# A change to a kernel

A Trainium2 kernel in raw Bass. Each change is traced through the code before it is run; then its result is given, and at the end why.

## The inputs

The reference program's inputs, by name, type and shape:

~~~text
x: float32 [3125, 64]
src: int32 [50000]
dst: int32 [50000]
edge_attr_64: float32 [50000, 64]
edge_type_8: int32 [50000]
edge_weight: float32 [50000]
L0_gnn_W1: float32 [128, 192]
L0_gnn_b1: float32 [128]
L0_gnn_W2: float32 [128, 384]
L0_gnn_b2: float32 [128]
L0_gnn_W3: float32 [64, 384]
L0_gnn_b3: float32 [64]
L1_gnn_W1: float32 [8, 64, 64]
L1_gnn_root1: float32 [64, 64]
L1_gnn_b1: float32 [64]
L1_gnn_W2: float32 [8, 64, 64]
L1_gnn_root2: float32 [64, 64]
L1_gnn_b2: float32 [64]
L2_gnn_W1: float32 [64, 64]
L2_gnn_b1: float32 [64]
L2_gnn_W2: float32 [64, 64]
L2_gnn_b2: float32 [64]
L3_gnn_W1_msg: float32 [128, 64]
L3_gnn_b1_msg: float32 [64]
L3_gnn_W1_app: float32 [128, 64]
L3_gnn_b1_app: float32 [64]
L3_gnn_W2_msg: float32 [128, 64]
L3_gnn_b2_msg: float32 [64]
L3_gnn_W2_app: float32 [128, 64]
L3_gnn_b2_app: float32 [64]
~~~

## The kernel

This version passes the check below. Parts that the changes do not touch are left out, as marked.

~~~python
from contextlib import ExitStack
import concourse.bass as bass
from concourse import mybir
FP32 = mybir.dt.float32
BF16 = mybir.dt.bfloat16
I32 = mybir.dt.int32
ALU = mybir.AluOpType
ACT = mybir.ActivationFunctionType
AX = mybir.AxisListType
P = 128
NODES = 3125
EDGES = 50000
F = 64
HID = 128
TYPES = 8
LN_EPS = 1e-5
SLOPE = 0.01
NB = -(-NODES // P)
FULLB = NODES // P
LASTN = NODES - FULLB * P
ROWS = NB * P
COLS = EDGES // P
TAIL = EDGES - COLS * P
EC = COLS + 1
SENT = NB * P
GRP = 8
RING = 4
TILES = -(-((EDGES + NB * (P - 1)) // P + 1) // (GRP * RING)) * GRP * RING
ITERS = TILES // (GRP * RING)
GPP = TILES // GRP
SLOTS = TILES * P
TILES_D = TILES + -(-(SLOTS - EDGES) // P)
META = 4
REC = META + F
SCOL = 15
SSTEPS = COLS // (2 * SCOL)
assert SSTEPS * 2 * SCOL == COLS
DCOL = 16
DSTEPS = TILES // (2 * DCOL)
assert DSTEPS * 2 * DCOL == TILES
MCH = 8
MT = TILES // MCH
PST = 10
PATCHES = -(-(TILES + NB * (NB - 1)) // (2 * PST)) * 2 * PST
PSTEPS = PATCHES // PST
PIN = 2 * PST
POUT = [2 * PST, PST]
PBANKS = 5
CBANKS = 2
CSETS = [GPP, PSTEPS - GPP]
assert CSETS[0] % 2 == CSETS[1] % 2 == 0 and CSETS[1] == GPP - 2
PH = PATCHES // 2
TK = 4
TQ = TILES // TK
BANK = 512
NG = 5
GB = NB // NG
assert NG * GB == NB
PASSES = (
# ... lines 60 to 62 left out
NPASS = len(PASSES)
GATHERS = [n for n, q in enumerate(PASSES) if not q.get("dense")]
DENSE = [n for n, q in enumerate(PASSES) if q.get("dense")]
ND = 6
CHB = 5
NCH = NB // CHB
TB = 5
PROJ = {
# ... lines 71 to 87 left out
def gnn_kernel(nc, a, out):
    ctx = ExitStack()
    with ctx:
        def sb(name, shape, dt=FP32):
            return ctx.enter_context(nc.sbuf_tensor(name, shape, dt))
        def sem(name):
            return ctx.enter_context(nc.semaphore(name))
        def dram(name, shape, dt=FP32):
            return nc.dram_tensor(name, shape, dt, kind="Internal").ap()
# ... lines 97 to 118 left out
        flat_sel = sel_ring[:, :, :, :].rearrange("p s g c -> p (s g c)")
# ... lines 120 to 124 left out
        big = sb("big", [P, NCH * CHB * P])
# ... lines 126 to 151 left out
        AEQ = (NB + 1) * TILES // 2
# ... lines 153 to 164 left out
        p_src, p_loc, p_keep = (area[:, o + n * PATCHES:o + (n + 1) * PATCHES] for n in range(3))
# ... lines 166 to 170 left out
        def nodes(name, d):
            return sb(name, [P, NB, d])
        x = nodes("x", F)
        xf = nodes("xf", HID)
        agg = nodes("agg", HID)
        h1 = area[:, 0:NB * HID].rearrange("p (b d) -> p b d", b=NB)
        hop = area[:, NB * HID:2 * NB * HID].rearrange("p (b d) -> p b d", b=NB)
        part = area[:, 2 * NB * HID:3 * NB * HID].rearrange("p (b d) -> p b d", b=NB)
        t64 = nodes("t64", F)
        r64 = nodes("r64", F)
        h64 = nodes("h64", F)
        def slots_of(t, n):
            return t[:, 0:n * P].rearrange("p (j c) -> p j c", j=n)
        flat_agg = agg[:, :, :].rearrange("p b d -> p (b d)")
        flat_xf = xf[:, :, :].rearrange("p b d -> p (b d)")
        flat_t64 = t64[:, :, :].rearrange("p b d -> p (b d)")
        to_rings = [slots_of(big[:, :], PIN), slots_of(flat_agg, PIN)]
        from_rings = [slots_of(flat_sel, PIN), slots_of(flat_xf, PIN)]
        patch_rings = [slots_of(flat_agg, POUT[0]), slots_of(flat_t64, POUT[1])]
        SUB = [range(0, 3), range(3, CHB)]
        turned_ring = area[:, 0:2 * 3 * P].rearrange("p (u c) -> p u c", u=2)
        xT = sb("xT", [P, 3, GB * P])
        mean = sb("mean", [P, NB])
        var = sb("var", [P, NB])
        std = sb("std", [P, NB])
        rstd = sb("rstd", [P, NB])
        cnt = sb("cnt", [P, NB])
        has = sb("has", [P, NB])
# ... lines 199 to 216 left out
        ps = ctx.enter_context(nc.psum_tensor("ps", [P, 8 * BANK], FP32))
# ... lines 218 to 222 left out
        sp_steps = sem("sp_steps")
# ... lines 224 to 254 left out
        chosen_read = sem("chosen_read")
        patches_ready = sem("patches_ready")
        to_near = sem("to_near")
        to_ready = sem("to_ready")
        from_made = sem("from_made")
        from_ready = sem("from_ready")
        patch_made = sem("patch_made")
        patch_summed = sem("patch_summed")
        ring_cleared = sem("ring_cleared")
        patch_stored = [[sem(f"patch_stored{k}_{j}") for j in range(POUT[k])] for k in range(2)]
        adj_in = [sem(f"adj_in{j}") for j in range(NCH)]
        adj_used = sem("adj_used")
        hop_in = sem("hop_in")
        table_stored = sem("table_stored")
        table_made = sem("table_made")
        acc_zeroed = sem("acc_zeroed")
        idx_ready = sem("idx_ready")
        gathered = [sem(f"gathered{k}") for k in range(RING)]
        sel_ready = sem("sel_ready")
# ... lines 274 to 290 left out
        def index_of(q):
            return row_typed if q.get("typed") else row_src
        edge_table = records_d.rearrange("(p t) r -> p t r", p=P)
        slot_table = records_s.rearrange("(p t) r -> p t r", p=P)
        FCOL = NB * F // REC
        filler = h64[:, :, :].rearrange("p b d -> p (b d)")[:, 0:FCOL * REC].rearrange("p (c r) -> p c r", r=REC)
        def fill_parts(n):
            return [(c, min(FCOL, n - c)) for c in range(0, n, FCOL)]
        S_USED = [16 * (SCOL * SSTEPS + 1), 16 * SCOL * SSTEPS]
        D_USED = [u + 16 * DCOL * DSTEPS for u in S_USED]
        N_EDGE_LOADS, N_WEIGHTS = 8, 29
        block = ctx.enter_context(nc.Block())
        @block.sync
        def _(sp):
# ... lines 305 to 310 left out
            def fill(table, n, done):
                for c, m in fill_parts(n):
                    sp.dma_start(table[:, c:c + m, :], filler[:, 0:m, :]).then_inc(done, 16)
# ... lines 314 to 338 left out
            def clear(matrix, i, h, done):
                for c in range(2):
                    sp.dma_start(matrix[bass.ds(i * (2 * P) + h * P, P), c * ROWS // 2:(c + 1) * ROWS // 2], zero)\
                        .then_inc(done, 16)
            def load_attr(i, h, first=False):
                if not first:
                    sp.wait_ge(scattered[h], 16 * SCOL * i)
                sp.dma_start(rec_ring[:, h, 0:SCOL, META:REC],
                             attr[:, bass.ds(i * 2 * SCOL + h * SCOL, SCOL), :]).then_inc(attr_in[h], 16)
                clear(adj, i, h, cleared)
            for h in range(2):
# ... lines 350 to 359 left out
            def load_chunks(table, c0):
                for c in range(MCH):
                    if c0 + c >= 2:
                        sp.wait_ge(chunk_used, c0 + c - 1)
                    sp.dma_start(chunk[c % 2], table[:, c * MT:(c + 1) * MT, :]).then_inc(chunk_in[c % 2], 16)
            load_chunks(slot_table, 0)
            def load_records(i, h):
                sp.wait_ge(scattered[h], i * (16 * DCOL) + S_USED[h])
                sp.dma_start(rec_ring[:, h, :, :], slot_table[:, bass.ds(i * 2 * DCOL + h * DCOL, DCOL), :])\
                    .then_inc(attr_in[h], 16)
                clear(adj_n, i, h, cleared_n)
# ... lines 371 to 374 left out
            sp.wait_ge(scattered[1], D_USED[1])
            load_chunks(edge_table, MCH)
            sp.wait_ge(patches_ready, 1)
            sp.wait_ge(cleared, 16 * 4 * SSTEPS)
            def store_patches(k, matrix, i, c0):
                _, at = nc.values_load_multi_w_load_instructions(
                    place_i[0:1, bass.ds(i * (2 * PST) + c0, PST)], engines=[mybir.EngineType.SP], min_val=0,
                    max_val=NB * P * ROWS + 2 * PST * P, skip_runtime_bounds_check_because="made from block numbers")
                for j in range(PST):
                    slot = (c0 + j) % POUT[k]
                    sp.wait_ge(patch_summed, i * (2 * PST) + (k * PATCHES + c0 + j + 1))
                    sp.sem_inc(sp_steps, 1)
                    sp.dma_start(bass.AP(tensor=matrix.tensor, offset=at[j], ap=[[ROWS, P], [1, P]]),
                                 patch_rings[k][:, slot, :]).then_inc(patch_stored[k][slot], 16)
            def all_stored(k):
                for stored in patch_stored[k]:
                    sp.wait_ge(stored, 16 * (PATCHES // POUT[k]))
            with sp.Fori(0, PSTEPS // 2) as i:
                for h in range(2):
                    store_patches(0, adj, i, h * PST)
            all_stored(0)
            def load_matrix(n, matrix):
                with sp.Fori(0, NB) as b:
                    for j in range(NCH):
                        sp.wait_ge(adj_used, b * NCH + (NB * NCH * n + j + 1))
                        sp.dma_start(adj_ring[:, j, :], matrix[bass.ds(b * P, P), j * CHB * P:(j + 1) * CHB * P])\
                            .then_inc(adj_in[j], 16)
            for n in range(ND):
                load_matrix(n, adj)
            for g, n in enumerate(GATHERS):
# ... lines 405 to 419 left out
                if PASSES[n].get("attr"):
                    with sp.Fori(0, ITERS) as i:
                        for s in range(RING):
                            sp.wait_ge(summed, i * RING + (GPP * g + s + 1))
                            sp.dma_start(attr_ring[:, s, :, :],
                                         edge_table[:, bass.ds(i * (RING * GRP) + s * GRP, GRP), META:REC])\
                                .then_inc(att_loaded[s], 16)
            sp.wait_ge(table_made, len(GATHERS) + 1)
            sp.dma_start(out[0:FULLB * P, :].rearrange("(b p) f -> p b f", p=P), x[:, 0:FULLB, :]).then_inc(out_stored, 16)
            sp.dma_start(out[FULLB * P:NODES, :], x[0:LASTN, FULLB, :]).then_inc(out_stored, 16)
            sp.wait_ge(out_stored, 32)
        @block.gpsimd
        def _(pool):
# ... lines 433 to 435 left out
            def put(table, h, j):
                nc.gpsimd.indirect_dma_start(
                    out=table, out_offset=bass.IndirectOffsetOnAxis(ap=slot_ring[:, h, j:j + 1], axis=0),
                    in_=rec_ring[:, h, j, :], in_offset=None).then_inc(scattered[h], 16)
            pool.wait_ge(filled_s, 16 * len(fill_parts(TILES)))
            with pool.Fori(0, SSTEPS) as i:
                for h in range(2):
# ... lines 443 to 450 left out
            pool.wait_ge(ranked, 2)
            pool.wait_ge(filled_d, 16 * len(fill_parts(TILES_D)))
            a0 = [16 * (SSTEPS + 1), 16 * SSTEPS]
            with pool.Fori(0, DSTEPS) as i:
                for h in range(2):
# ... lines 456 to 458 left out
                    for j in range(DCOL):
                        put(records_d, h, j)
            nc.gpsimd.iota(p_iota_i, pattern=[[1, PATCHES]], base=0, channel_multiplier=0).then_inc(iota_made, 1)
            pool.wait_ge(iota_made, 5)
            nc.gpsimd.iota(p_iota_i, pattern=[[0, PSTEPS // 2], [P, 2 * PST]], base=NB * P * ROWS, channel_multiplier=0)\
# ... lines 464 to 484 left out
        def _(pe):
# ... lines 486 to 502 left out
            def choose(lhs):
                for m, t in enumerate(lhs):
                    for h in range(2):
                        for k in range(TK):
                            last = nc.tensor.matmul(ps[:, (2 * m + h) * BANK:(2 * m + h) * BANK + PH],
                                                    ones[0:TQ, :] if t is None else t[:, k, :],
                                                    member[:, k, h * PH:(h + 1) * PH], start=k == 0, stop=k + 1 == TK)
                last.then_inc(chosen, 1)
            choose([src_t, shift_t, loc_t, w_t])
            pe.wait_ge(chosen_read, 1)
            choose([tile_t, None])
            pe.wait_ge(patches_ready, 1)
            def patches(k, i, w, c0, bank0, banks, first=False):
                pe.wait_ge(to_ready, i * (w // PST) + (k * PSTEPS + c0 // PST + 1))
                pe.wait_ge(from_ready, i * (w // PST) + (k * PSTEPS + c0 // PST + 1))
                for j in range(PST):
                    if not (first and j < banks):
                        pe.wait_ge(patch_summed, i * w + (k * PATCHES + c0 + j + 1 - banks))
                    b0 = (bank0 + j % banks) * BANK
                    slot = (c0 + j) % PIN
                    nc.tensor.matmul(ps[:, b0:b0 + P], to_rings[k][:, slot, :], from_rings[k][:, slot, :],
                                     start=True, stop=True, skip_group_check=True).then_inc(patch_made, 1)
            patches(0, 0, 2 * PST, 0, 0, PBANKS, first=True)
            patches(0, 0, 2 * PST, PST, 0, PBANKS)
            with pe.Fori(1, PSTEPS // 2) as i:
                for h in range(2):
                    patches(0, i, 2 * PST, h * PST, 0, PBANKS)
            pe.wait_ge(patch_summed, PATCHES)
            pe.wait_ge(weights_in, 16 * N_WEIGHTS)
            def zero_acc(n):
                q = PASSES[n]
                banks = -(-NB * (HID if q.get("dense") else F) // BANK)
                for k in range(banks):
                    last = nc.tensor.matmul(ps[:, k * BANK:(k + 1) * BANK], zeros[:, 0:P], zeros[:, :],
                                            start=True, stop=False, skip_group_check=True)
                last.then_inc(acc_zeroed, 1)
                if n == 0:
                    for free, m in ((summed, RING), (adj_used, NCH), (ct_used, 2), (ct_ready, 2)):
                        nc.tensor.matmul(ps[:, 0:1], zeros[:, 0:P], zeros[:, 0:1],
                                         start=False, stop=False, skip_group_check=True).then_inc(free, m)
            def close_pass():
                nc.tensor.matmul(ps[:, 0:1], zeros[:, 0:P], zeros[:, 0:1],
                                 start=False, stop=False, skip_group_check=True).then_inc(acc_done, 1)
            def turned_pass(n, of):
                m = DENSE.index(n)
# ... lines 548 to 550 left out
                def turn(i, k, u):
                    j, sub = u // 2, SUB[u % 2]
                    before = (r0 + k) * 2 * NCH + u
                    if u % 2 == 0:
                        pe.wait_ge(adj_in[j], i * (16 * TB) + 16 * (NB * m + k + 1))
                    pe.wait_ge(ct_ready, i * (TB * 2 * NCH) + (before + 1))
                    pe.sem_inc(pe_steps, 1)
                    for q, c in enumerate(sub):
                        last = nc.tensor.transpose(ps[:, (TB + u % 2) * BANK + q * P:(TB + u % 2) * BANK + (q + 1) * P],
                                                   adj_ring[:, j, c * P:(c + 1) * P], ident[:, :])
                    last.then_inc(ct_turned, 1)
                def multiply(i, k, u):
                    j, sub = u // 2, SUB[u % 2]
                    if u == 0:
                        pe.wait_ge(row_saved, i * TB + (r0 + k + 1))
                    pe.wait_ge(ct_ready, i * (TB * 2 * NCH) + ((r0 + k) * 2 * NCH + u + 3))
                    for q, c in enumerate(sub):
                        last = nc.tensor.matmul(ps[:, k * BANK:k * BANK + P], turned_ring[:, u % 2, q * P:(q + 1) * P],
                                                of[:, j * CHB + c, :], start=u == 0 and q == 0,
                                                stop=u + 1 == 2 * NCH and q + 1 == len(sub), skip_group_check=True)
                    last.then_inc(ct_used, 1)
                    if u % 2:
                        pe.sem_inc(adj_used, 1)
# ... lines 574 to 598 left out
            def sum_group(n, i, s):
                q = PASSES[n]
                d = F
                g = GPP * GATHERS.index(n)
                _, at = nc.values_load_multi_w_load_instructions(
                    blk64[0:1, bass.ds(i * (RING * GRP) + s * GRP, GRP)], engines=[mybir.EngineType.PE],
                    min_val=0, max_val=(NB - 1) * d, skip_runtime_bounds_check_because="blocks are 0..24")
                if q.get("attr"):
                    l0 = GPP * (n - (NPASS - 2))
                    pe.wait_ge(att_relu, i * RING + (l0 + s + 1))
                else:
                    pe.wait_ge(gathered[s], i * (16 * GRP) + 16 * GRP * (ITERS * GATHERS.index(n) + 1))
                pe.wait_ge(sel_ready, i * RING + (g + s + 1))
                for j in range(GRP):
                    rhs = (relu_ring if q.get("attr") else msg_ring)[:, s, j * d:(j + 1) * d]
                    last = nc.tensor.matmul(ps[:, bass.ds(at[j], d)], sel_ring[:, s, j, :], rhs,
                                            start=False, stop=False, skip_group_check=True)
                last.then_inc(summed, 1)
            def turn_attr(l, i, s, first=False):
                n = NPASS - 2 + l
                pe.wait_ge(att_loaded[s], i * 16 + 16 * (ITERS * l + 1))
                if not first:
                    pe.wait_ge(att_ready, i * RING + (GPP * l + s))
                pe.sem_inc(pe_steps, 1)
                for j in range(GRP):
                    last = nc.tensor.transpose(ps[0:F, ATT0 + j * P:ATT0 + (j + 1) * P], attr_ring[:, s, j, :], ident[:, :])
                last.then_inc(att_turned, 1)
            def project_attr(l, i, s, first=False):
                pe.wait_ge(att_ready, i * RING + (GPP * l + s + 1))
                if not first:
                    pe.wait_ge(att_added, i * RING + (GPP * l + s))
                m0 = MSG0 + BANK * (s % 2)
                for j in range(GRP):
                    last = nc.tensor.matmul(ps[:, m0 + j * F:m0 + (j + 1) * F], attrT[:, j * P:(j + 1) * P],
                                            w_msge[l][:, :], start=True, stop=True, skip_group_check=True)
                last.then_inc(att_projected, 1)
            def run_pass(n):
# ... lines 636 to 638 left out
                if q.get("attr"):
                    l = n - (NPASS - 2)
                    turn_attr(l, 0, 0, first=(l == 0))
                    project_attr(l, 0, 0, first=(l == 0))
                    def steps(i, last=False):
                        for s in range(RING):
                            more = not (last and s == RING - 1)
                            ni, ns = (i, s + 1) if s + 1 < RING else (i + 1, 0)
                            if more:
                                turn_attr(l, ni, ns)
                            sum_group(n, i, s)
                            if more:
                                project_attr(l, ni, ns)
                    with pe.Fori(0, ITERS - 1) as i:
                        steps(i)
                    steps(ITERS - 1, last=True)
                else:
                    m = GATHERS.index(n)
                    def steps(i, last=False):
                        for s in range(RING):
                            if not (last and m == 1 and s >= RING - 2):
                                patches(1, i, RING * PST, (GPP * m + s) * PST, 4, CBANKS)
                            sum_group(n, i, s)
                    with pe.Fori(0, ITERS - 1) as i:
                        steps(i)
                    steps(ITERS - 1, last=True)
                close_pass()
            def project(name, inputs, weights, bias=None, weights2=None):
                q = PROJ[name]
                d = q["d"]
                pitch = 256 if d == 3 * F else d
                for g in range(NG):
                    m = q["index"] * NG + g
                    for k, (of, kd) in enumerate(zip(inputs, q["k"])):
# ... lines 673 to 680 left out
                        last.then_inc(turned, 1)
                    pe.wait_ge(turned_sb, q["tr0"] + (g + 1) * len(q["k"]))
                    if m:
                        pe.wait_ge(product_out, m)
# ... lines 685 to 696 left out
            def flat(t):
                return t[:, :, :].rearrange("p k n -> p (k n)")
# ... lines 699 to 732 left out
        def _(act):
            def make_records(i, h, waited, n=SCOL):
                c = bass.ds(i * (2 * SCOL) + h * SCOL, n)
                if waited is not None:
                    act.wait_ge(scattered[h], waited)
                for w, t in enumerate((src_i, dst_i, ew, typ_i)):
                    nc.scalar.copy(rec_ring[:, h, 0:n, w], t[:, c])
                nc.scalar.copy(slot_ring[:, h, 0:n], slot_i[0][:, c]).then_inc(slots_ready, 1)
# ... lines 741 to 748 left out
            act.wait_ge(patches_ready, 1)
            def select_to(k, i, w, c0, first=False):
                h = c0 // PST % 2
                if not first:
                    act.wait_ge(patch_made, i * w + (k * PATCHES + c0 - PST))
                for j in range(PST):
                    nc.scalar.activation(to_rings[k][:, h * PST + j, :], iota_f[:, :], ACT.Abs,
                                         bias=p_loc[:, bass.ds(i * w + (c0 + j), 1)]).then_inc(to_near, 1)
                act.wait_ge(to_near, i * w + (k * PATCHES + c0 + PST))
                t = to_rings[k][:, h * PST:(h + 1) * PST, :]
                nc.scalar.activation(t, t, ACT.Relu, bias=1.0, scale=-1.0).then_inc(to_ready, 1)
# ... lines 760 to 764 left out
            def count_pass(m):
                with act.Fori(0, CSETS[m] // 2) as i:
                    for h in range(2):
                        select_to(1, i, 2 * PST, (m * CSETS[0] + h) * PST)
            def turned_out(m):
                t0 = 2 * NCH * NB * m
                with act.Fori(0, NB) as b:
                    for u in range(2 * NCH):
                        act.wait_ge(ct_turned, b * (2 * NCH) + (t0 + u + 1))
                        act.wait_ge(ct_used, b * (2 * NCH) + (t0 + u + 1))
                        n = len(SUB[u % 2]) * P
                        nc.scalar.copy(turned_ring[:, u % 2, 0:n], ps[:, (TB + u % 2) * BANK:(TB + u % 2) * BANK + n]).then_inc(ct_ready, 1)
            def turn_out(name):
                q = PROJ[name]
                for g in range(NG):
                    for k, kd in enumerate(q["k"]):
                        t = q["tr0"] + g * len(q["k"]) + k
                        m = q["index"] * NG + g
                        act.wait_ge(turned, t + 1)
                        if m:
                            act.wait_ge(product, m)
                        nc.scalar.copy(xT[0:kd, k, :], ps[0:kd, TR0:TR0 + GB * P]).then_inc(turned_sb, 1)
            def make_std(n):
                act.wait_ge(var_made, n)
                nc.scalar.activation(std[:, :], var[:, :], ACT.Sqrt).then_inc(std_made, 1)
            def attr_out(l, i, s, first=False):
                act.wait_ge(att_turned, i * RING + (GPP * l + s + 1))
                if not first:
                    act.wait_ge(att_projected, i * RING + (GPP * l + s))
                nc.scalar.copy(attrT, ps[0:F, ATT0:ATT0 + GRP * P]).then_inc(att_ready, 1)
            def attr_pass(l):
                attr_out(l, 0, 0, first=(l == 0))
                def steps(i, last=False):
                    for s in range(RING):
                        act.wait_ge(att_added, i * RING + (GPP * l + s + 2))
                        nc.scalar.activation(relu_ring[:, s, :], relu_ring[:, s, :], ACT.Relu).then_inc(att_relu, 1)
                        if not (last and s == RING - 1):
                            ni, ns = (i, s + 1) if s + 1 < RING else (i + 1, 0)
                            attr_out(l, ni, ns)
                with act.Fori(0, ITERS - 1) as i:
                    steps(i)
                steps(ITERS - 1, last=True)
# ... lines 807 to 829 left out
        def _(dve):
            done = [0]
            def step(ins):
                ins.then_inc(dve_step, 1)
                done[0] += 1
                dve.wait_ge(dve_step, done[0])
# ... lines 836 to 858 left out
            def rank(k, n):
                eq = eq_all[:, 0:(NB + 1) * n].rearrange("p (b c) -> p b c", c=n)
                cum = cum_all[:, 0:(NB + 1) * n].rearrange("p (b c) -> p b c", c=n)
                with dve.Fori(0, NB + 1) as b:
                    v.tensor_scalar(eq[:, bass.ds(b, 1), :].rearrange("p a c -> p (a c)"), blk_f[:, 0:n],
                                    iota_f[:, bass.ds(b, 1)], None, ALU.is_equal).then_inc(dve_step, 1)
                    dve.wait_ge(dve_step, b + (done[0] + 1))
                    row = eq[:, bass.ds(b, 1), :].rearrange("p a c -> p (a c)")
# ... lines 867 to 887 left out
            def tile_blocks():
                step(v.memset(tblk[:, :], 0.0))
                for b in range(1, NB):
                    step(v.scalar_tensor_tensor(tblk[:, :], tile0_f[:, :], start[0:1, b:b + 1], tblk[:, :],
                                                ALU.is_ge, ALU.add))
                step(v.tensor_scalar(blk64[:, :], tblk[:, :], float(F), None, ALU.mult))
            def split_ids(ids, n=TILES):
                step(v.tensor_copy(low_i[:, 0:n], ids))
                step(v.tensor_scalar(blk_i[:, 0:n], low_i[:, 0:n], 7, None, ALU.logical_shift_right))
                step(v.tensor_scalar(low_i[:, 0:n], low_i[:, 0:n], P - 1, None, ALU.bitwise_and))
            def rows_of(to):
                v.scalar_tensor_tensor(to, low_i[:, :], float(NB), blk_i[:, :], ALU.mult, ALU.add)
            def place_of(to, ids):
                step(v.tensor_scalar(to, blk_i[:, :], float(NB - 1), float(-P), ALU.min, ALU.mult))
                step(v.tensor_tensor(to, ids, to, ALU.add))
# ... lines 903 to 938 left out
            v.engine_nop().then_inc(blocks_made, 1)
            def banks(m):
                return ps[0:TQ, m * BANK:(m + 1) * BANK].rearrange("p (k c) -> p k c", k=TK)
            dve.wait_ge(tiles_turned, 1)
# ... lines 943 to 970 left out
            def two(t):
                return t.rearrange("p (h c) -> p h c", h=2)
            def chosen_at(m):
                return ps[:, 2 * m * BANK:2 * (m + 1) * BANK].rearrange("p (h c) -> p h c", h=2)[:, :, 0:PH]
# ... lines 975 to 985 left out
            r = slice(0, 1)
            step(v.scalar_tensor_tensor(two(p_tmp)[r], chosen_at(0)[r], float(P * ROWS), two(p_trash)[r],
                                        ALU.mult, ALU.subtract))
            step(v.scalar_tensor_tensor(p_tmp[r], p_blk[r], float(P), p_tmp[r], ALU.mult, ALU.add))
            step(v.tensor_scalar(p_blk[r, 0:PATCHES - 1], p_keep[r, 1:PATCHES], -1.0, 1.0, ALU.mult, ALU.add))
            step(v.memset(p_blk[r, PATCHES - 1:PATCHES], 1.0))
            step(v.scalar_tensor_tensor(p_blk[r], p_id[r], 0.0, p_blk[r], ALU.is_lt, ALU.mult))
            step(v.tensor_tensor(p_tmp[r], p_tmp[r], p_blk[r], ALU.mult))
            step(v.tensor_tensor(place_i[:, :], p_tmp[r], p_trash[r], ALU.add))
            step(v.memset(patch_rings[0], 0.0))
            v.engine_nop().then_inc(patches_ready, 1)
            iota_set = iota_f[:, :].unsqueeze(1).to_broadcast([P, PST, P])
            def select_from(k, i, w, c0):
                h = c0 // PST % 2
                places = p_src[:, bass.ds(i * w + c0, PST)].unsqueeze(2).to_broadcast([P, PST, P])
                v.tensor_tensor(from_rings[k][:, h * PST:(h + 1) * PST, :], iota_set, places, ALU.is_equal)\
                    .then_inc(from_made if k == 0 else from_ready, 1)
            def join_patches(k, i, w, c0, bank0, banks, first=False):
                for j in range(PST):
                    n = k * PATCHES + c0 + j
                    slot = (c0 + j) % POUT[k]
                    dve.wait_ge(patch_made, i * w + (n + 1))
                    if not first:
                        dve.wait_ge(patch_stored[k][slot], i * (16 * w // POUT[k]) + 16 * ((c0 + j) // POUT[k]))
                    if not (first and n == 0):
                        dve.wait_ge(patch_summed, i * w + n)
                    b0 = (bank0 + j % banks) * BANK
                    v.scalar_tensor_tensor(patch_rings[k][:, slot, :], patch_rings[k][:, (slot - 1) % POUT[k], :],
                                           p_keep[:, bass.ds(i * w + (c0 + j), 1)], ps[:, b0:b0 + P],
                                           ALU.mult, ALU.add).then_inc(patch_summed, 1)
            for h in range(2):
                select_from(0, 0, 2 * PST, h * PST)
            for h in range(2):
                join_patches(0, 0, 2 * PST, h * PST, 0, PBANKS, first=True)
                select_from(0, 1, 2 * PST, h * PST)
            with dve.Fori(1, PSTEPS // 2 - 1) as i:
                for h in range(2):
                    join_patches(0, i, 2 * PST, h * PST, 0, PBANKS)
                    select_from(0, i, 2 * PST, (h + 2) * PST)
            for h in range(2):
                join_patches(0, PSTEPS // 2 - 1, 2 * PST, h * PST, 0, PBANKS)
            dve.wait_ge(patch_summed, PATCHES)
            dve.wait_ge(x_in, 32)
            step(v.memset(xf[:, :, F:HID], 0.0))
            step(v.tensor_copy(xf[:, :, 0:F], x[:, :, :]))
            v.engine_nop().then_inc(hop_in, 1)
            def prepare(n, i, s):
                q = PASSES[n]
                g = GPP * GATHERS.index(n) + s
                c0 = i * (RING * GRP) + s * GRP
                dve.wait_ge(summed, i * RING + (g + 1))
                v.tensor_copy(idx_ring[:, s, :], index_of(q)[:, bass.ds(c0, GRP)]).then_inc(idx_ready, 1)
                places = loc_dst[:, bass.ds(c0, GRP)].unsqueeze(2).to_broadcast([P, GRP, P])
                v.tensor_tensor(sel_ring[:, s, :, :], iota_f[:, :].unsqueeze(1).to_broadcast([P, GRP, P]), places,
                                ALU.is_equal).then_inc(sel_ready, 1)
            def run_pass(n):
                if PASSES[n].get("attr"):
                    l = n - (NPASS - 2)
                    prepare(n, 0, 0)
                    prepare(n, 0, 1)
                    def steps(i, last=False):
                        for s in range(RING):
                            if not (last and s >= RING - 2):
                                ni, ns = (i, s + 2) if s + 2 < RING else (i + 1, s + 2 - RING)
                                prepare(n, ni, ns)
                            dve.wait_ge(gathered[s], i * (16 * GRP) + 16 * GRP * (ITERS * GATHERS.index(n) + 1))
                            dve.wait_ge(att_projected, i * RING + (GPP * l + s + 1))
                            m0 = MSG0 + BANK * (s % 2)
                            v.tensor_tensor(relu_ring[:, s, :], ps[:, m0:m0 + GRP * F], msg_ring[:, s, 0:GRP * F],
                                            ALU.add).then_inc(att_added, 1)
                    with dve.Fori(0, ITERS - 1) as i:
                        steps(i)
                    steps(ITERS - 1, last=True)
                else:
                    m = GATHERS.index(n)
                    if m == 0:
                        dve.wait_ge(cleared_n, 16 * 4 * DSTEPS)
                        step(v.memset(patch_rings[1], 0.0))
                        for h in range(2):
                            select_from(1, 0, 2 * PST, h * PST)
                    prepare(n, 0, 0)
                    prepare(n, 0, 1)
                    def steps(i, last=False):
                        for s in range(RING):
                            if not (last and s >= RING - 2):
                                ni, ns = (i, s + 2) if s + 2 < RING else (i + 1, s + 2 - RING)
                                prepare(n, ni, ns)
                            if last and m == 1 and s >= RING - 2:
                                continue
                            c0 = (GPP * m + s) * PST
                            join_patches(1, i, RING * PST, c0, 4, CBANKS)
                            if not (last and m == 1):
                                select_from(1, i, RING * PST, c0 + 2 * PST)
                    with dve.Fori(0, ITERS - 1) as i:
                        steps(i)
                    steps(ITERS - 1, last=True)
                dve.wait_ge(acc_done, n + 1)
            def sums(n):
                return ps[:, 0:NB * F].rearrange("p (b d) -> p b d", d=F)
            def dense_sums(c=0, d=F):
                return ps[:, 0:NB * HID].rearrange("p (b d) -> p b d", d=HID)[:, :, c:c + d]
            def drain_products(name, post):
                q = PROJ[name]
                d = q["d"]
                pitch = 256 if d == 3 * F else d
                for g in range(NG):
                    dve.wait_ge(product, q["index"] * NG + g + 1)
                    b = slice(g * GB, (g + 1) * GB)
                    first = ps[:, 0:GB * pitch].rearrange("p (b d) -> p b d", d=pitch)[:, :, 0:d]
                    second = ps[:, SECOND0:SECOND0 + GB * F].rearrange("p (b d) -> p b d", d=F)
                    post(b, first, second).then_inc(product_out, 1)
            def wide_of(t, n=F):
                return t.unsqueeze(2).to_broadcast([P, NB, n])
            def layernorm(z, n):
                step(v.tensor_reduce(mean[:, :], z, AX.X, ALU.add))
                step(v.tensor_scalar(mean[:, :], mean[:, :], 1.0 / F, None, ALU.mult))
                step(v.tensor_tensor(z, z, wide_of(mean[:, :]), ALU.subtract))
                step(v.tensor_tensor(x[:, :, :], z, z, ALU.mult))
                step(v.tensor_reduce(var[:, :], x[:, :, :], AX.X, ALU.add))
                v.tensor_scalar(var[:, :], var[:, :], 1.0 / F, LN_EPS, ALU.mult, ALU.add).then_inc(var_made, 1)
                dve.wait_ge(std_made, n)
                step(v.reciprocal(rstd[:, :], std[:, :]))
                step(v.tensor_tensor(x[:, :, :], z, wide_of(rstd[:, :]), ALU.mult))
            def signal(s):
                v.engine_nop().then_inc(s, 1)
            def leaky(to):
                def post(b, first, second):
                    step(v.tensor_copy(to[:, b, :], first))
                    return v.scalar_tensor_tensor(to[:, b, :], to[:, b, :], SLOPE, to[:, b, :], ALU.mult, ALU.max)
                return post
            def along(t):
                return t[:, :].unsqueeze(1).to_broadcast([P, GB, F])
            def relational(k):
                def post(b, first, second):
                    v.tensor_tensor(r64[:, b, :], second, along(b_root[k]), ALU.add)
                    return v.tensor_copy(wide[:, b, :], first)
                return post
            def hyper(b, first, second):
                return v.tensor_copy(agg[:, b, 0:F], first[:, :, 0:F])
            def message(k):
                def post(b, first, second):
                    v.tensor_tensor(t64[:, b, :], first[:, :, 0:F], along(b_msg[k]), ALU.add)
                    return v.tensor_tensor(r64[:, b, :], first[:, :, F:HID], along(b_app[k]), ALU.add)
                return post
            def inverse_degree(k, counts):
                step(v.tensor_copy(cnt[:, :], counts))
                v.tensor_scalar(has[:, :], cnt[:, :], 1.0, None, ALU.min)
                step(v.tensor_scalar(inv[k][:, :], cnt[:, :], 1.0, None, ALU.max))
                step(v.reciprocal(inv[k][:, :], inv[k][:, :]))
                step(v.tensor_tensor(inv[k][:, :], inv[k][:, :], has[:, :], ALU.mult))
            v.engine_nop().then_inc(att_added, 1)
            def saved(n):
                dve.wait_ge(acc_saved, n)
# ... lines 1139 to 1160 left out
            def split(b, first, second):
                v.tensor_copy(part[:, b, :], first[:, :, 0:2 * F])
                return v.tensor_copy(agg[:, b, 0:F], first[:, :, 2 * F:3 * F])
# ... lines 1164 to 1183 left out
            signal(proj_in)
            drain_products("rgcn2", relational(1))
            signal(table_made)
            run_pass(7)
            v.tensor_tensor(h64[:, :, :], sums(7), r64[:, :, :], ALU.add).then_inc(acc_saved, 1)
            dve.wait_ge(acc_saved, 8)
            step(v.tensor_tensor(h64[:, :, :], h64[:, :, :], x[:, :, :], ALU.add))
            layernorm(h64[:, :, :], 2)
            signal(proj_in)
            v.memset(agg[:, :, F:F + 1], 1.0)
            v.memset(agg[:, :, F + 1:HID], 0.0)
            drain_products("hyper1", hyper)
            dve.wait_ge(product_out, 6 * NG)
            signal(hop_in)
            for k in range(2):
                n = 8 + 2 * k
                if k == 0:
                    v.engine_nop().then_inc(row_saved, TB)
                with dve.Fori(0, NB // TB) as i:
                    for b in range(TB):
                        dve.wait_ge(ct_used, i * (2 * NCH * TB) + (2 * NCH * (NB * k + b + 1) + 2))
                        v.tensor_copy(xf[:, bass.ds(i * TB + b, 1), :].rearrange("p a d -> p (a d)"),
                                      ps[:, b * BANK:b * BANK + P]).then_inc(row_saved, 1)
                dve.wait_ge(row_saved, TB + NB * (k + 1))
                if k == 0:
# ... lines 1209 to 1231 left out
            def applied(kept, to):
                def post(b, first, second):
                    step(v.tensor_tensor(r64[:, b, :], first[:, :, 0:F], r64[:, b, :], ALU.add))
                    return v.scalar_tensor_tensor(to[:, b, :], r64[:, b, :], 0.0, kept[:, b, :], ALU.max, ALU.add)
                return post
# ... lines 1237 to 1246 left out
            drain_products("app2", applied(h64, h64))
            dve.wait_ge(product_out, NG * len(PROJ))
            step(v.tensor_tensor(h64[:, :, :], h64[:, :, :], x[:, :, :], ALU.add))
            layernorm(h64[:, :, :], 4)
            signal(table_made)
def kernel(**inputs):
# ... lines 1253 to 1255 left out
    def arr(name):
        return np.ascontiguousarray(inputs[name])
# ... lines 1258 to 1277 left out
    for name, v in arrays.items():
        feeds["in_" + name] = v
        aps[name] = nc.dram_tensor("in_" + name, v.shape, mybir.dt.from_np(v.dtype), kind="ExternalInput").ap()
    out = nc.dram_tensor("out_0", (NODES, F), FP32, kind="ExternalOutput").ap()
# ... lines 1282 to 1285 left out
~~~

## The check

Each version is built for the chip and then run in the instruction-level simulator with its race detector on. The run must end, and the outputs must be finite and agree with the reference within bounds. A version can fail by a data race, a semaphore race, a deadlock, NaN or inf, wrong values, a read of memory that it has not written, or a refusal by the build. The simulator fills memory that was never written with NaN and refuses most reads of bytes that still belong to an earlier tile.

## Change 1, to the kernel above

~~~diff
--- before.py
+++ after.py
@@ -43,10 +43,9 @@
 PST = 10
 PATCHES = -(-(TILES + NB * (NB - 1)) // (2 * PST)) * 2 * PST
 PSTEPS = PATCHES // PST
-PIN = 2 * PST
-POUT = [2 * PST, PST]
-PBANKS = 5
-CBANKS = 2
+PSLOTS = 2 * PST
+PBANK0 = [0, 4]
+PBANKS = [5, 4]
 CSETS = [GPP, PSTEPS - GPP]
 assert CSETS[0] % 2 == CSETS[1] % 2 == 0 and CSETS[1] == GPP - 2
 PH = PATCHES // 2
@@ -184,9 +183,12 @@
         flat_agg = agg[:, :, :].rearrange("p b d -> p (b d)")
         flat_xf = xf[:, :, :].rearrange("p b d -> p (b d)")
         flat_t64 = t64[:, :, :].rearrange("p b d -> p (b d)")
-        to_rings = [slots_of(big[:, :], PIN), slots_of(flat_agg, PIN)]
-        from_rings = [slots_of(flat_sel, PIN), slots_of(flat_xf, PIN)]
-        patch_rings = [slots_of(flat_agg, POUT[0]), slots_of(flat_t64, POUT[1])]
+        to_rings = [slots_of(big[:, :], PSLOTS), slots_of(flat_agg, PSLOTS)]
+        from_rings = [slots_of(flat_sel, PSLOTS), slots_of(flat_xf, PSLOTS)]
+        patch_rings = [[flat_agg[:, j * P:(j + 1) * P] for j in range(PSLOTS)],
+                       [flat_t64[:, j * P:(j + 1) * P] for j in range(PST)]
+                       + [t[:, j * P:(j + 1) * P] for t in (flat_agg, flat_xf) for j in range(PSLOTS, NB)]]
+        assert len(patch_rings[1]) == PSLOTS
         SUB = [range(0, 3), range(3, CHB)]
         turned_ring = area[:, 0:2 * 3 * P].rearrange("p (u c) -> p u c", u=2)
         xT = sb("xT", [P, 3, GB * P])
@@ -261,7 +263,7 @@
         patch_made = sem("patch_made")
         patch_summed = sem("patch_summed")
         ring_cleared = sem("ring_cleared")
-        patch_stored = [[sem(f"patch_stored{k}_{j}") for j in range(POUT[k])] for k in range(2)]
+        patch_stored = [[sem(f"patch_stored{k}_{h}") for h in range(2)] for k in range(2)]
         adj_in = [sem(f"adj_in{j}") for j in range(NCH)]
         adj_used = sem("adj_used")
         hop_in = sem("hop_in")
@@ -381,14 +383,15 @@
                     place_i[0:1, bass.ds(i * (2 * PST) + c0, PST)], engines=[mybir.EngineType.SP], min_val=0,
                     max_val=NB * P * ROWS + 2 * PST * P, skip_runtime_bounds_check_because="made from block numbers")
                 for j in range(PST):
-                    slot = (c0 + j) % POUT[k]
-                    sp.wait_ge(patch_summed, i * (2 * PST) + (k * PATCHES + c0 + j + 1))
-                    sp.sem_inc(sp_steps, 1)
+                    slot = (c0 + j) % PSLOTS
+                    if j % (PST // 2) == 0:
+                        sp.wait_ge(patch_summed, i * (2 * PST) + (k * PATCHES + c0 + j + PST // 2))
+                        sp.sem_inc(sp_steps, 1)
                     sp.dma_start(bass.AP(tensor=matrix.tensor, offset=at[j], ap=[[ROWS, P], [1, P]]),
-                                 patch_rings[k][:, slot, :]).then_inc(patch_stored[k][slot], 16)
+                                 patch_rings[k][slot]).then_inc(patch_stored[k][c0 // PST % 2], 16)
             def all_stored(k):
                 for stored in patch_stored[k]:
-                    sp.wait_ge(stored, 16 * (PATCHES // POUT[k]))
+                    sp.wait_ge(stored, 16 * (PATCHES // 2))
             with sp.Fori(0, PSTEPS // 2) as i:
                 for h in range(2):
                     store_patches(0, adj, i, h * PST)
@@ -512,21 +515,21 @@
             pe.wait_ge(chosen_read, 1)
             choose([tile_t, None])
             pe.wait_ge(patches_ready, 1)
-            def patches(k, i, w, c0, bank0, banks, first=False):
+            def patches(k, i, w, c0, first=False):
                 pe.wait_ge(to_ready, i * (w // PST) + (k * PSTEPS + c0 // PST + 1))
                 pe.wait_ge(from_ready, i * (w // PST) + (k * PSTEPS + c0 // PST + 1))
                 for j in range(PST):
-                    if not (first and j < banks):
-                        pe.wait_ge(patch_summed, i * w + (k * PATCHES + c0 + j + 1 - banks))
-                    b0 = (bank0 + j % banks) * BANK
-                    slot = (c0 + j) % PIN
-                    nc.tensor.matmul(ps[:, b0:b0 + P], to_rings[k][:, slot, :], from_rings[k][:, slot, :],
+                    if j % 2 == 0 and not (first and j < 2 * PBANKS[k]):
+                        pe.wait_ge(patch_summed, i * w + (k * PATCHES + c0 + j + 2 - 2 * PBANKS[k]))
+                    at = (PBANK0[k] + (c0 + j) // 2 % PBANKS[k]) * BANK + j % 2 * P
+                    slot = (c0 + j) % PSLOTS
+                    nc.tensor.matmul(ps[:, at:at + P], to_rings[k][:, slot, :], from_rings[k][:, slot, :],
                                      start=True, stop=True, skip_group_check=True).then_inc(patch_made, 1)
-            patches(0, 0, 2 * PST, 0, 0, PBANKS, first=True)
-            patches(0, 0, 2 * PST, PST, 0, PBANKS)
+            patches(0, 0, 2 * PST, 0, first=True)
+            patches(0, 0, 2 * PST, PST)
             with pe.Fori(1, PSTEPS // 2) as i:
                 for h in range(2):
-                    patches(0, i, 2 * PST, h * PST, 0, PBANKS)
+                    patches(0, i, 2 * PST, h * PST)
             pe.wait_ge(patch_summed, PATCHES)
             pe.wait_ge(weights_in, 16 * N_WEIGHTS)
             def zero_acc(n):
@@ -657,7 +660,7 @@
                     def steps(i, last=False):
                         for s in range(RING):
                             if not (last and m == 1 and s >= RING - 2):
-                                patches(1, i, RING * PST, (GPP * m + s) * PST, 4, CBANKS)
+                                patches(1, i, RING * PST, (GPP * m + s) * PST)
                             sum_group(n, i, s)
                     with pe.Fori(0, ITERS - 1) as i:
                         steps(i)
@@ -992,7 +995,7 @@
             step(v.scalar_tensor_tensor(p_blk[r], p_id[r], 0.0, p_blk[r], ALU.is_lt, ALU.mult))
             step(v.tensor_tensor(p_tmp[r], p_tmp[r], p_blk[r], ALU.mult))
             step(v.tensor_tensor(place_i[:, :], p_tmp[r], p_trash[r], ALU.add))
-            step(v.memset(patch_rings[0], 0.0))
+            step(v.memset(patch_rings[0][-1], 0.0))
             v.engine_nop().then_inc(patches_ready, 1)
             iota_set = iota_f[:, :].unsqueeze(1).to_broadcast([P, PST, P])
             def select_from(k, i, w, c0):
@@ -1000,30 +1003,31 @@
                 places = p_src[:, bass.ds(i * w + c0, PST)].unsqueeze(2).to_broadcast([P, PST, P])
                 v.tensor_tensor(from_rings[k][:, h * PST:(h + 1) * PST, :], iota_set, places, ALU.is_equal)\
                     .then_inc(from_made if k == 0 else from_ready, 1)
-            def join_patches(k, i, w, c0, bank0, banks, first=False):
+            def join_patches(k, i, w, c0, first=False):
+                if not first:
+                    dve.wait_ge(patch_stored[k][c0 // PST % 2], i * (16 * w // 2) + 16 * PST * (c0 // PSLOTS))
                 for j in range(PST):
                     n = k * PATCHES + c0 + j
-                    slot = (c0 + j) % POUT[k]
-                    dve.wait_ge(patch_made, i * w + (n + 1))
-                    if not first:
-                        dve.wait_ge(patch_stored[k][slot], i * (16 * w // POUT[k]) + 16 * ((c0 + j) // POUT[k]))
+                    slot = (c0 + j) % PSLOTS
+                    if j % 2 == 0:
+                        dve.wait_ge(patch_made, i * w + (n + 2))
                     if not (first and n == 0):
                         dve.wait_ge(patch_summed, i * w + n)
-                    b0 = (bank0 + j % banks) * BANK
-                    v.scalar_tensor_tensor(patch_rings[k][:, slot, :], patch_rings[k][:, (slot - 1) % POUT[k], :],
-                                           p_keep[:, bass.ds(i * w + (c0 + j), 1)], ps[:, b0:b0 + P],
+                    at = (PBANK0[k] + (c0 + j) // 2 % PBANKS[k]) * BANK + j % 2 * P
+                    v.scalar_tensor_tensor(patch_rings[k][slot], patch_rings[k][slot - 1],
+                                           p_keep[:, bass.ds(i * w + (c0 + j), 1)], ps[:, at:at + P],
                                            ALU.mult, ALU.add).then_inc(patch_summed, 1)
             for h in range(2):
                 select_from(0, 0, 2 * PST, h * PST)
             for h in range(2):
-                join_patches(0, 0, 2 * PST, h * PST, 0, PBANKS, first=True)
+                join_patches(0, 0, 2 * PST, h * PST, first=True)
                 select_from(0, 1, 2 * PST, h * PST)
             with dve.Fori(1, PSTEPS // 2 - 1) as i:
                 for h in range(2):
-                    join_patches(0, i, 2 * PST, h * PST, 0, PBANKS)
+                    join_patches(0, i, 2 * PST, h * PST)
                     select_from(0, i, 2 * PST, (h + 2) * PST)
             for h in range(2):
-                join_patches(0, PSTEPS // 2 - 1, 2 * PST, h * PST, 0, PBANKS)
+                join_patches(0, PSTEPS // 2 - 1, 2 * PST, h * PST)
             dve.wait_ge(patch_summed, PATCHES)
             dve.wait_ge(x_in, 32)
             step(v.memset(xf[:, :, F:HID], 0.0))
@@ -1060,7 +1064,7 @@
                     m = GATHERS.index(n)
                     if m == 0:
                         dve.wait_ge(cleared_n, 16 * 4 * DSTEPS)
-                        step(v.memset(patch_rings[1], 0.0))
+                        step(v.memset(patch_rings[1][-1], 0.0))
                         for h in range(2):
                             select_from(1, 0, 2 * PST, h * PST)
                     prepare(n, 0, 0)
@@ -1073,7 +1077,7 @@
                             if last and m == 1 and s >= RING - 2:
                                 continue
                             c0 = (GPP * m + s) * PST
-                            join_patches(1, i, RING * PST, c0, 4, CBANKS)
+                            join_patches(1, i, RING * PST, c0)
                             if not (last and m == 1):
                                 select_from(1, i, RING * PST, c0 + 2 * PST)
                     with dve.Fori(0, ITERS - 1) as i:
@@ -1190,6 +1194,8 @@
             step(v.tensor_tensor(h64[:, :, :], h64[:, :, :], x[:, :, :], ALU.add))
             layernorm(h64[:, :, :], 2)
             signal(proj_in)
+            for stored in patch_stored[1]:
+                dve.wait_ge(stored, 16 * (PATCHES // 2))
             v.memset(agg[:, :, F:F + 1], 1.0)
             v.memset(agg[:, :, F + 1:HID], 0.0)
             drain_products("hyper1", hyper)
~~~

### Trace

1. Hunks in order.
   - Constants: `PIN`, `POUT` and `CBANKS` go. `PSLOTS`=20, `PBANK0`=[0,4] and `PBANKS`=[5,4] come.
   - Rings: `patch_rings` become lists of 20 slots. For k=1 these are t64 blocks 0..9, agg blocks 20..24 and xf blocks 20..24.
   - Semaphores: `patch_stored` shrinks to one per half.
   - SP: one wait per five stores, fewer `sp_steps` increments, and a total of `16 * (PATCHES // 2)`.
   - PE: two patches share a PSUM bank, with a wait on even j.
   - DVE: only slot 19 is cleared. The stored wait comes once per ten patches and the made wait once per pair.
   - Call sites lose their bank arguments.
   - A new wait on both `patch_stored[1]` semaphores stands before the agg memsets.

2. Numbers. NB=25, TILES=416, ITERS=13, GPP=52, PATCHES=1020, PSTEPS=102, CSETS=[52,50]. PATCHES//2 = 510, so the final stored target is 8160 per half.

3. Does the bank formula stay consistent across loop trips?
   - It uses c0+j without i. For k=0, w=20 gives 10 pairs per trip and 10 % 5 = 0.
   - For k=1, w=40 gives 20 pairs and 20 % 4 = 0. The m=1 base of 520 is pair 260, and 260 % 4 = 0.
   - c0=10 starts at pair 5, which is bank 0 for k=0 and bank 5 for k=1. PE and DVE use the same expression, so both agree.

4. Can PE write a bank that DVE is still reading?
   - PE waits `patch_summed >= base + c0 + j + 2 - 2*PBANKS[k]`. For global even patch g, the earlier pair in that bank is g-2B and g-2B+1. Its completion is the count g-2B+2, exactly the waited value.
   - First trip, k=0: j<10 is skipped by `first`; c0=10, j=0 waits for 2. First of k=1: PATCHES-6, already met.
   - In the other direction DVE waits `patch_made >= n + 2` on even j, so both matmuls of the pair are finished before either half is read. The bank holds no PE write during a DVE read, as the PSUM collision rule of the Trainium skill requires.

5. Does the second `start=True` spoil the first patch in the same bank? The Trainium skill's PSUM page says that a first matmul clears bits over the bank, not data, and neither patch accumulates afterwards. Columns 0..127 and 128..255 are disjoint. Both values survive.

6. Are banks 6 and 7 free in gather passes?
   - `sums` takes 25*64=1600 columns, banks 0..3, and `sum_group` stays inside that.
   - Before a pass, projection outputs and `TR0` may lie in the upper banks; those constants are left out. PE waits `turned_sb` after each transpose, so ACT's read is over.
   - DVE's `second` read precedes the instruction that carries `product_out`. Where PE waits before `zero_acc` in `run_pass` is left out. `zero_acc` already overwrites banks 0..3 of those that hold `first`, which DVE reads last.
   - After pass m=0 the last pair is 259, bank 7. The projection that follows takes its input from DVE code issued behind that join and announced by `signal(proj_in)`. No printed line leaves a gap.

7. Store counts against DVE's new wait.
   - For k=0, trip i waits 160*i on each half, which is ten stores of 16 per earlier trip.
   - For k=1, `i*320 + 160*(c0//20)`: s=0,1 add 0 and s=2,3 add 160. At m=1, c0=520 adds 26*160=4160, and 52 earlier steps give 26 per half.
   - Ten DMAs share one semaphore. The Trainium skill warns that a partial count shows nothing when DMAs in flight share one. Here the awaited value is the full total of every store issued so far on that half. The next store on it needs `patch_summed` beyond this point, so nothing else can fill the count.

8. SP side. At j=0 it waits for c0+5 and at j=5 for c0+10. Stores 0..4 and 5..9 each read only summed slots. The dropped waits at the other j are implied. No printed line waits on `sp_steps`.

9. Slot chain. `patch_rings[k][slot - 1]` at slot 0 is index -1, slot 19, cleared with `step` in both k. Slot j reads slot j-1, guarded by `patch_summed >= n`. Slot 0 of the next round reads slot 19 while SP may read it too, and two reads do not conflict. Nothing reads a slot before its write, so clearing one slot suffices.

10. Do the new k=1 slots overlap live data?
    - `to_rings[1]` and `from_rings[1]` are columns 0..2559 of agg and xf, and the new slots are 2560..3199. They are disjoint, and both tensors have 3200 columns.
    - Earlier users of xf: the memset of block 24 directly precedes `select_from`, which overwrites xf blocks 0..19 at the same place.
    - Earlier users of agg: DVE's first write of block 20 comes after `patch_made` for c0=10. That matmul waited `to_ready`, behind ACT's writes into agg blocks 0..19.
    - Between the two gather passes the from-ring in xf was already live, so a whole-tensor write of xf there would have hit the old ring too. A write of agg, or one confined to xf blocks 20..24, cannot be excluded, since lines 1164 to 1183 are left out.

11. After pass 7, who reuses the new slots? `v.memset(agg[:, :, F:F + 1], 1.0)` reaches blocks 20..24, which SP may still be storing. The added loop waits for 8160 on both halves first. The hyper drain and the later xf row copies follow it in DVE order. t64 is rewritten later still.

12. Could that wait hang? Steps per half: 51, times ten stores of 16, is 8160. Inside `store_patches` the stores wait only for `patch_summed`, whose last value comes within pass 7. The k=1 call sites on SP are left out, but the older code already needed nearly every store on time for its 10-slot ring.

13. Deadlock inside a step? At j=8, k=1, PE waits for c0+2. DVE reaches that join after `prepare` of s+2, which needs sums only through s-1, and PE issued those before. DVE then needs `patch_made` c0+2, already done. `select_from` still runs after the made wait for c0+10, so the from-ring half is free. The loop advances.

14. Operands. Slots are [128,128] SBUF slices and `in1` is the only PSUM tensor, so the forms are legal as before. SBUF does not grow and there are fewer semaphores. No printed line still uses a removed name.

15. Weighing. No fault is found. The riskiest access is the reuse of agg and xf blocks 20..24 as store sources. It is closed by the added `dve.wait_ge(stored, 16 * (PATCHES // 2))` and by the half-wise wait in `join_patches`. The residual risk lies in the left-out lines. The forecast is that the version passes.

Verdict before the run: it passes the check (chance of passing: 84 in 100).

### Result

The version passed the check.

## Why change 1 passed

A near version failed with a data race:

~~~text
RaceCondition: Single-core race (core 0)
WRITE(agg) without proper synchronization with prior op READ(agg) that updates patch_stored1_1 to 8016, but this WRITE only waited on patch_stored1_1 >= 8000. The prior op is SDMA packets on HWDGE queue of SP (qSPDynamicHW) engines 0,1,2,3,4,5,6,7,8,9,10,11,12,13,14,15 (#3033 on engine 0).
Prior Instruction I-971 :  SP DMACopy out=[dt.float32@adj_n_set:R[SP_tmp_969][[3200, 128], [1, 128]], R64[SP_bcreg1_lo:SP_bcreg1_hi]] in=[dt.float32@agg_set+2560:[[3200, 128], [1, 128]], R64[SP_bcreg1_lo:SP_bcreg1_hi]] queue=qSPDynamicHW mode=Copy oob_is_err=True cce_op=AluOpType.bypass single_packet=False ant_dge_precooked=True  update:S[patch_stored1_1]+=16
[cut]
~~~

From that version to this one:

~~~diff
--- before.py
+++ after.py
@@ -1195,4 +1195,6 @@
             layernorm(h64[:, :, :], 2)
             signal(proj_in)
+            for stored in patch_stored[1]:
+                dve.wait_ge(stored, 16 * (PATCHES // 2))
             v.memset(agg[:, :, F:F + 1], 1.0)
             v.memset(agg[:, :, F + 1:HID], 0.0)
~~~

After pass 7 the code rewrites bytes that SP may still be reading. `patch_rings[1]` slots 10..14 now lie in agg from column 2560, and `v.memset(agg[:, :, F:F + 1], 1.0)` with its neighbour covers all 25 blocks. Inside `join_patches` each wait covers only the stores of the previous round on that half. The last half-1 join has i=12 and c0=530, so it waits for 12\*320 + 160\*26 = 8000. Its own ten stores raise `patch_stored1_1` from 8000 to 8160, and DVE never waits for them there.

The near version's message shows this: a DMA reading `agg_set+2560` (slot 10) updates the semaphore to 8016, while the later write had waited only for 8000. The added loop over `patch_stored[1]` waits for `16 * (PATCHES // 2)` = 8160 on both halves, which is every store.

The deciding rule is that an engine may rewrite a buffer only once it is ordered after the completion of the DMA reading it, here by a wait for the full completion count. The message enforces it. The DMA page says that only the full increment of 16 shows a DMA complete. 8160 is the total of 51\*10 stores, so no other DMA can fill it.

Before the change, `patch_rings[1]` lay wholly in t64, so these memsets did not meet the stores.

The trace in hindsight. The forecast was right. Step 11 decided it: it named the agg memset against SP's stores and the 8160 wait that the near version lacks. Step 7 correctly closed the sharing of one semaphore by ten DMAs. Step 13 is false in "needs sums only through s-1": `summed` starts at RING=4 and `prepare` for s+2 waits for s+3, so groups through s-2 suffice; its conclusion stands. Step 6 leaned on program order and on the left-out `run_pass`, `TR0` and `SECOND0`; steps 10 and 12 on left-out lines between the gather passes and on SP's k=1 calls. The pass settles these doubts for the simulator only; a chip run is not run.

To carry over. When a ring of DMA source slots is moved into a tensor that other code reuses, check the first write after the ring's last round: the ring's own waits leave the final stores uncovered, so that write must be ordered after them, for example by a wait for the full total.
